# Reordering the attention score blocks, value groups and max handling in the per-step schedule

A Trainium2 kernel in raw Bass, reviewed for correctness before it was run.

## The reference

~~~python
import numpy as np
import jax
import jax.numpy as jnp
def _softmax(x, axis=-1):
    return jax.nn.softmax(x, axis=axis)
def _gelu(x):
    return jax.nn.gelu(x, approximate=True)
def _silu(x):
    return jax.nn.silu(x)
def _sigmoid(x):
    return jax.nn.sigmoid(x)
def _layernorm(x, axis=-1, eps=1e-05):
    m = jnp.mean(x, axis=axis, keepdims=True)
    v = jnp.var(x, axis=axis, keepdims=True)
    return (x - m) / jnp.sqrt(v + eps)
def _scatter_add(tgt, idx, src, axis=0):
    return tgt.at[idx].add(src)
def _segment_sum(src, seg, n):
    return jax.ops.segment_sum(src, seg, n)
kernel_name = 'mk_seq_preln_d1_jaxref_r4_3ef11b'
def setup_inputs(seed: int=0):
    np.random.seed(seed)
    _w = jnp.asarray
    def _L0_attn_setup():
        import jax, jax.numpy as jnp
        import numpy as np
        HIDDEN = 1024
        NUM_HEADS = 32
        HEAD_DIM = HIDDEN // NUM_HEADS
        B, S = (2, 256)
        def _alibi_slopes(n):
            start = 2.0 ** (-2.0 ** (-(np.log2(n) - 3)))
            return np.array([start ** (i + 1) for i in range(n)], dtype=np.float32)
        key = jax.random.key(seed)
        k1, k2, k3, k4 = jax.random.split(key, 4)
        hidden_states = jax.random.normal(k1, (B, S, HIDDEN), jnp.float32)
        Wq = jax.random.normal(k2, (HIDDEN, HIDDEN), jnp.float32) * 0.02
        Wkv = jax.random.normal(k3, (HIDDEN, 2 * HEAD_DIM), jnp.float32) * 0.02
        Wo = jax.random.normal(k4, (HIDDEN, HIDDEN), jnp.float32) * 0.02
        return {'hidden_states': hidden_states, 'Wq': Wq, 'Wkv': Wkv, 'Wo': Wo}
    _L0_attn_in = _L0_attn_setup()
    def _L0_ffn_setup():
        import jax, jax.numpy as jnp
        import numpy as np
        IN_FEATURES = 1024
        def _dequantize(qweight, scale, zero_point):
            N, K_packed = qweight.shape
            groups = K_packed // 3
            p = qweight.reshape(N, groups, 3)
            v0 = p[:, :, 0] & 63
            v1 = p[:, :, 0] >> 6 & 63
            v2 = p[:, :, 1] & 63
            v3 = p[:, :, 2] & 63
            unpacked = jnp.stack([v0, v1, v2, v3], axis=2).reshape(N, groups * 4)
            unpacked = unpacked[:, :IN_FEATURES]
            return (unpacked.astype(jnp.float32) - zero_point) * scale
        key = jax.random.key(seed)
        k1, k2, k3, k4, k5 = jax.random.split(key, 5)
        x = jax.random.normal(k1, (8, 512, 1024), dtype=jnp.float32)
        qweight = jax.random.randint(k2, (1024, 768), 0, 1024, dtype=jnp.int32)
        weight_scale = jax.random.uniform(k3, (1024, 1), dtype=jnp.float32) * 0.02 + 0.001
        weight_zero_point = jax.random.uniform(k4, (1024, 1), dtype=jnp.float32) * 63.0
        bias = jax.random.normal(k5, (1024,), dtype=jnp.float32)
        return {'x': x, 'qweight': qweight, 'weight_scale': weight_scale, 'weight_zero_point': weight_zero_point, 'bias': bias}
    _L0_ffn_in = _L0_ffn_setup()
    _d = {'L0_attn_hidden_states': _L0_attn_in['hidden_states'], 'L0_attn_Wq': _L0_attn_in['Wq'], 'L0_attn_Wkv': _L0_attn_in['Wkv'], 'L0_attn_Wo': _L0_attn_in['Wo'], 'L0_ffn_qweight': _L0_ffn_in['qweight'], 'L0_ffn_weight_scale': _L0_ffn_in['weight_scale'], 'L0_ffn_weight_zero_point': _L0_ffn_in['weight_zero_point'], 'L0_ffn_bias': _L0_ffn_in['bias']}
    _x0 = _d['L0_attn_hidden_states']
    _d['L0_attn_hidden_states'] = jax.random.normal(jax.random.fold_in(jax.random.key(seed), 1), (4, 512, 1024), dtype=_x0.dtype)
    del _x0
    return _d
def reference(L0_attn_hidden_states, L0_attn_Wq, L0_attn_Wkv, L0_attn_Wo, L0_ffn_qweight, L0_ffn_weight_scale, L0_ffn_weight_zero_point, L0_ffn_bias):
    def _L0_attn_ref(hidden_states, Wq, Wkv, Wo):
        import jax, jax.numpy as jnp
        import numpy as np
        HIDDEN = 1024
        NUM_HEADS = 32
        HEAD_DIM = HIDDEN // NUM_HEADS
        B, S = (2, 256)
        def _alibi_slopes(n):
            start = 2.0 ** (-2.0 ** (-(np.log2(n) - 3)))
            return np.array([start ** (i + 1) for i in range(n)], dtype=np.float32)
        b, s, h = hidden_states.shape
        scale = HEAD_DIM ** (-0.5)
        q = (hidden_states @ Wq).reshape(b, s, NUM_HEADS, HEAD_DIM)
        kv = hidden_states @ Wkv
        k, v = (kv[..., :HEAD_DIM], kv[..., HEAD_DIM:])
        scores = jnp.einsum('bqhd,bkd->bhqk', q, k) * scale
        pos = jnp.arange(s)
        slopes = jnp.asarray(_alibi_slopes(NUM_HEADS))
        bias = slopes[:, None, None] * (pos[None, None, :] - pos[None, :, None]).astype(jnp.float32)
        causal = pos[None, :] <= pos[:, None]
        scores = jnp.where(causal[None, None], scores + bias[None], -jnp.inf)
        attn = jax.nn.softmax(scores, axis=-1)
        out = jnp.einsum('bhqk,bkd->bqhd', attn, v).reshape(b, s, h)
        return out @ Wo
    def _L0_ffn_ref(x, qweight, weight_scale, weight_zero_point, bias):
        import jax, jax.numpy as jnp
        import numpy as np
        IN_FEATURES = 1024
        def _dequantize(qweight, scale, zero_point):
            N, K_packed = qweight.shape
            groups = K_packed // 3
            p = qweight.reshape(N, groups, 3)
            v0 = p[:, :, 0] & 63
            v1 = p[:, :, 0] >> 6 & 63
            v2 = p[:, :, 1] & 63
            v3 = p[:, :, 2] & 63
            unpacked = jnp.stack([v0, v1, v2, v3], axis=2).reshape(N, groups * 4)
            unpacked = unpacked[:, :IN_FEATURES]
            return (unpacked.astype(jnp.float32) - zero_point) * scale
        w = _dequantize(qweight, weight_scale, weight_zero_point)
        return jnp.einsum('bsk,nk->bsn', x, w) + bias
    x = L0_attn_hidden_states
    x = x + _L0_attn_ref(_layernorm(x, axis=-1), L0_attn_Wq, L0_attn_Wkv, L0_attn_Wo)
    x = x + _L0_ffn_ref(_layernorm(x, axis=-1), L0_ffn_qweight, L0_ffn_weight_scale, L0_ffn_weight_zero_point, L0_ffn_bias)
    return x
_drawn_inputs = setup_inputs
def setup_inputs(seed=0):
    import zlib
    import numpy as np
    out = dict(_drawn_inputs(seed))
    spreads = {}
    factors = {}
    for name, (base, spread) in spreads.items():
        noise = np.random.default_rng([zlib.crc32(name.encode()), seed]).standard_normal(out[name].shape)
        drawn = base * np.exp(spread * noise) if base else spread * noise
        out[name] = jnp.asarray(drawn.astype(out[name].dtype))
    for name, factor in factors.items():
        out[name] = (out[name] * factor).astype(out[name].dtype)
    return out
~~~

## The kernel before

This version passed the check below.

Parts that the change does not touch are left out, as marked.

~~~python
from contextlib import ExitStack
import concourse.bass as bass
import numpy as np
from concourse import mybir
ALU = mybir.AluOpType
ACT = mybir.ActivationFunctionType
F32 = mybir.dt.float32
F32R = mybir.dt.float32r
BF16 = mybir.dt.bfloat16
I32 = mybir.dt.int32
P = 128
B, S, D = 4, 512, 1024
HEADS, HD = 32, 32
ROWS = B * S
CK = D // P
TPB = S // P
TILES = ROWS // P
GROUPS = HEADS // 4
EPS = 1e-5
LOWEST = -3.0e38
ABOVE = 40.0
SCALE = float(HD) ** -0.5
R_BIAS, R_MAX, R_END = 96, 98, 100
KB_LEN = tuple(S - P * kb for kb in range(4))
PT_COLS = sum(KB_LEN)
ADD_AT = 0
PT_AT = (384, 896, 1280, 1536)
PT_ROW = 1664
UNITS = tuple((kb, j, 1) for kb in (0, 1) for j in range(4)) + ((2, 0, 2), (2, 2, 2), (3, 0, 4))
NU = len(UNITS)
TURN_AT = 2
RING = NU + 1
UNITS_TO = (4, 8, 10, 11)
STEPS = GROUPS * B
HEADS_ALL = 4 * STEPS
AHEAD = 8
HALVES = 2 * CK
# ... lines 38 to 41 left out
def layer(nc, x, x_t, wq, wkv, wo, qweight_t, rows, kpos, slopes, out_t, qh_d, ql_d, ext_d, wi_d, inv_d, o_d, st_d):
    ctx = ExitStack()
    with ctx:
        def sem(name):
            return ctx.enter_context(nc.semaphore(name))
        def tensors(stack, side="left"):
            def sb(name, shape, dt=F32):
                return stack.enter_context(nc.sbuf_tensor(name, shape, dt, side=side))
# ... lines 50 to 120 left out
        p_s = ctx.enter_context(nc.psum_tensor("p_s", [P, 3, S], F32))
        p_st = ctx.enter_context(nc.psum_tensor("p_st", [P, 3, S], F32))
        p_o2 = ctx.enter_context(nc.psum_tensor("p_o2", [P, 2, S], F32))
        p_o, p_sum = p_o2[:, 0, :], p_o2[:, 1, :]
        p_q = (p_o, p_sum, p_s[:, 0, :], p_s[:, 1, :], p_s[:, 2, :])
        p_kv = p_st[:, 0, :]
        p_vt = p_st[:, 1, :].rearrange("p (i q) -> p i q", i=TPB)
        p_mean = p_st[:, 2, :]
        ring = [p_s[:, 0, :], p_s[:, 1, :], p_s[:, 2, :], p_st[:, 0, :], p_st[:, 1, :]]
        p_mean2, p_ysum, p_var = p_o, p_sum, p_st[:, 2, :]
        consts = sem("consts")
        xs_in = [sem(f"xs_in{c}") for c in range(CK)]
# ... lines 133 to 152 left out
        mx_clear = sem("mx_clear")
        s_done, max_done, mt_done, mh_done, ml_done = (sem(n) for n in ("s_done", "max_done", "mt_done", "mh_done", "ml_done"))
        st_done, exp_done, cut_done, add_done = sem("st_done"), sem("exp_done"), sem("cut_done"), sem("add_done")
        v_done, pv_done, o_taken, sums_taken, inv_done = (
# ... lines 157 to 162 left out
        x2_in = [[sem(f"x2_in{i}{h}") for h in range(2)] for i in range(2)]
        o_in = [sem(f"o_in{i}") for i in range(4)]
        inv_in = [sem(f"inv_in{i}") for i in range(2)]
        inv_1_in = [sem(f"inv_1_in{i}") for i in range(6)]
        o_norm, o_hi, o_lo = (sem(n) for n in ("o_norm", "o_hi", "o_lo"))
        tile_done, evicted = sem("tile_done"), sem("evicted")
        acc_done, pr_hi, pr_lo, summed = (sem(n) for n in ("acc_done", "pr_hi", "pr_lo", "summed"))
        centred, y_hi, y_lo, squared, sq_added = (sem(n) for n in ("centred", "y_hi", "y_lo", "squared", "sq_added"))
        ys_raw, dev_done, rstd_done, ysn_done = (sem(n) for n in ("ys_raw", "dev_done", "rstd_done", "ysn_done"))
        offset_done, pre_done, res_done = sem("offset_done"), sem("pre_done"), sem("res_done")
        first_pre = sem("first_pre")
        stored = [[sem(f"stored{i}{h}") for h in range(2)] for i in range(2)]
        LASTB = B - 1
        BY_ACT = (6, 7, 4, 5) + tuple(range(2 * TPB, TILES))
        IN_ORDER = tuple(range(TPB)) + BY_ACT
        APART = {6: qi[:, :].bitcast(F32), 7: qw[:, :].bitcast(F32)}
        CENTRE = {4: (0, 1), 5: (2, 3), 6: (4, 5), 7: (6, 7)}
        TURN_M = (2, 3, 3)
        UNPACK = {2: 0, 6: 1}
        EARLY = {3: (4, 0, 4), 4: (0, 4, 8), 5: (0, 12, 8), 6: (0, 20, 8), 7: (0, 28, 4)}
        TURN_IN = ((5, 3), (4, 0), (4, 0))
        x_rows = x.rearrange("b s d -> (b s) d")
        xt_v = x_t.rearrange("b c p q -> b p c q")
        qw_v = qweight_t.rearrange("(a p j) n -> a j p n", a=2, j=3)
        st_v = st_d.rearrange("b (i p) -> b i p", p=P)
        wi_v = wi_d.rearrange("m p e n -> p m e n")
        pair = (qt[:, 0, :], qt[:, 1, :], mean_b[:, :], rstd_b[:, 0, :])
        LATER = {6: (8,), 7: (9,)}
        WQ_ORDER = [u for c in range(CK) for u in (c,) + LATER.get(c, ())] + [10, 11, 12, 13, 14, 15]
        PHASES = (("o", 0), ("o", 1), ("f", 0), ("o", 2), ("f", 1), ("o", 3), ("f", 2), ("f", 3))
        MEAN, YSUM, SQUARES = range(3)
        OWN = 2
        SPILL_AT = (0, P, 3 * P, 6 * P)
        BANK, BANK_AT = (0, 0, 1, 2), (0, P, 0, 0)
        BANK_LAST = (1, 1, 2, 3)
        def xt(b, low):
            return (xt0 if b % 2 == 0 else xt1)[:, CK * low:CK * low + CK, :]
        def x_tile(T):
            return APART[T] if T in APART else xin[:, T % 3, :]
        def x_landed(T):
            if T in APART:
                return x_apart[T % 2], 16
            return x_in[T % 3], 16 * sum(i % 3 == T % 3 and i not in APART for i in range(T + 1))
        def bank(n):
            return n % 5 if n <= CK * LASTB else (n - CK * LASTB - 1) % 2
        def bank_before(n):
            return max((i for i in range(n) if bank(i) == bank(n)), default=-1)
        def qw_loads(e):
            return sum(i % 4 != 1 for i in range(e + 1))
        def scores_of(n):
            qb = n % 4
            return p_s[:, BANK[qb], BANK_AT[qb]:BANK_AT[qb] + (qb + 1) * P]
        def place(k):
            return k if k < TURN_AT else k + 1
        def turned_stats(b):
            return (p_st[:, 1, :] if b == 0 else p_mean)[0:2 * TPB, 0:P]
        def turned_max(s):
            return p_st[:, (TURN_AT if s > 0 else 2) % 3, 0:P]
        def wo_half(w, h):
            return ob[:, h % 4, :] if w is ob else w[:, h // 2, S * (h % 2):S * (h % 2) + S]
        def flat(ap):
            return ap.rearrange("p a n -> p (a n)")
        def tile_at(kind, t, m):
            return CK * PHASES.index((kind, t)) + m
        def o_part(k, low):
            return (o_b if k // CK == 1 else o_a)[:, k % CK, low, :]
        def y_part(t, m, low):
            return o_a[:, m, low, :] if t == B - 1 else (yl if low else yh)[:, m, :]
        def x2_part(t, m):
            return x2[t % 2][:, m, :]
        def own_place(k):
            return {CK: 0, CK + 1: 1, CK + 2: 2, CK + 3: 3, CK + 6: 4, CK + 7: 5}.get(k)
        def inv_turn(k):
            return k if k < CK else k - 4 if k < 2 * CK else k - 6
        def inv_at(k):
            return inv_b[:, inv_turn(k) % 2, :] if own_place(k) is None else inv_1[:, own_place(k), :]
        def inv_landed(k):
            if own_place(k) is not None:
                return inv_1_in[own_place(k)], 16
            return inv_in[inv_turn(k) % 2], 16 * (inv_turn(k) // 2) + 16
        def o_normal_at(k):
            return inv_at(k) if k // CK == 1 else ob[:, k % 4, :]
        def xc_at(t, m):
            k = CK * t + m
            return xc[:, k % 3, :] if t < B - 1 else (xc[:, 0, :], xc[:, 1, :], xc[:, 2, :], inv_b[:, 0, :], inv_b[:, 1, :],
                                                      ob[:, 3, :])[m % 6]
        def squares_of(t):
            return ysn[:, :] if t < B - 1 else ob[:, 2, :]
        def scaled_at(t, m):
            return xc[:, m % 3, :] if t < 2 else ob[:, m % 2, :]
        block = ctx.enter_context(nc.Block("layer"))
        @block.sync
        def _(sp):
            def load_wq(u):
                half, c = u // CK, u % CK
                at_least(sp, raw_in[c], 16 * half)
                sp.dma_start(raw[:, u, :], wq[half, c]).then_inc(raw_in[c], 16)
            def load_x(T):
                before = max((i for i in range(T) if i % 3 == T % 3 and i not in APART), default=-1)
                if T not in APART and before in BY_ACT:
                    sp.wait_ge(sq_done, BY_ACT.index(before) + 1)
                elif T not in APART:
                    at_least(sp, ln_stats, 2 * before + 2)
                sp.dma_start(x_tile(T), x_rows[T * P:(T + 1) * P, :]).then_inc(x_landed(T)[0], 16)
            def load_xs(b, c):
                at_least(sp, x_lo, CK * (b - 1) + c + 1)
                sp.dma_start(xs[:, c, :], x_t[b, c]).then_inc(xs_in[c], 16)
# ... lines 270 to 281 left out
            def load_codes(e):
                if e % 4 != 1:
                    at_least(sp, unpacked, e)
                    sp.wait_ge(sq_done, BY_ACT.index(7) + 1)
                    sp.dma_start(qw[:, :], qw_v[e // 4, max(e % 4 - 1, 0)]).then_inc(qw_in, 16)
            def project(b):
                more = b < LASTB
# ... lines 289 to 333 left out
            def store_max(s):
                sp.wait_ge(ml_done, s + 1)
                for r, src in enumerate((mh, ml)):
                    sp.dma_start(qst[s % 4][R_MAX + r:R_MAX + r + 1, :, :].bitcast(F32).rearrange("a j (t q) -> a (j t) q", t=4),
# ... lines 338 to 345 left out
            def attend(s):
# ... lines 347 to 351 left out
                if s == 1:
# ... lines 353 to 355 left out
                    sp.wait_ge(wt_out, 16 * 2 * B)
                if 1 <= s <= HALVES:
                    load_wo(s - 1)
                for k in range(CK):
# ... lines 360 to 388 left out
            def load_o(k):
                b, g = k // CK, k % CK
                if k < 4:
                    sp.wait_ge(wo_lo, HALVES)
                sp.wait_ge(o_out, 16 * k + 16)
                if CK + 4 <= k < 2 * CK:
                    sp.wait_ge(o_norm, k - 3)
                elif 2 * CK <= k < 2 * CK + 4:
                    sp.wait_ge(o_norm, 2 * CK)
                else:
                    at_least(sp, o_lo, k - 3)
                sp.dma_start(ob[:, k % 4, :], o_d[b, g]).then_inc(o_in[k % 4], 16)
            def load_inv(k):
                b, g = k // CK, k % CK
                sp.wait_ge(inv_out, 16 * (b + 1))
                if own_place(k) is not None:
                    sp.wait_ge(st_done, NU * (STEPS - 1 if own_place(k) < 4 else STEPS))
                elif 2 * CK <= k < 2 * CK + 2:
                    sp.wait_ge(o_lo, k - 3)
                else:
# ... lines 409 to 501 left out
        def _(pool):
# ... lines 503 to 533 left out
            def add_square(t, m):
# ... lines 535 to 537 left out
                if m > 1:
                    pool.wait_ge(sq_added, 7 * t + m - 1)
                elif t < LASTB:
                    at_least(pool, pre_done, CK * t)
                else:
# ... lines 543 to 560 left out
            pool.affine_select(out=own, in_=own, compare_op=ALU.is_ge, fill=LOWEST, base=0,
                               pattern=[[-1, P]], channel_multiplier=1).then_inc(consts, 1)
            for at in (0, 8):
                pool.memset(pick[:, at:at + 7], 0.0).then_inc(consts, 1)
            pool.memset(mr[:, 0, 0:TPB], 0.0).then_inc(consts, 1)
            for m in mx:
# ... lines 567 to 610 left out
        def _(pe):
# ... lines 612 to 630 left out
            def keys_values(b, c, low):
# ... lines 632 to 637 left out
                else:
# ... lines 639 to 641 left out
                    if c == CK - 1:
                        last.then_inc(kv_done, 1)
            def queries(b, m, c, what):
                n, cols = CK * b + m, slice(m * P, (m + 1) * P)
                dst, wh, wl = p_q[bank(n)], wqh[:, c, cols], wql[:, c, cols]
                if what < 2:
                    if c == 0 and what == 0:
                        at_least(pe, q_freed, bank_before(n) + 1)
                    if b == 0:
                        pe.wait_ge((wq_hi, wq_lo)[what], WQ_ORDER.index(CK * (m // 4) + c) + 1)
                    pe.matmul(dst, (wh, wl)[what], xt(b, 0)[:, c, :], start=(c == 0 and what == 0), stop=False)
                else:
                    last = pe.matmul(dst, wh, xt(b, 1)[:, c, :], start=False, stop=(c == CK - 1))
                    if c == CK - 1:
                        last.then_inc(q_done, 1)
            def turn_v(b):
                pe.wait_ge(kt_done, 4 * b + 4)
                if b == 0:
                    pe.wait_ge(st_taken, 1)
                at_least(pe, vst_done, b)
                for i in range(TPB):
                    last = pe.transpose(p_vt[:, i, :], kt[:, i * P:(i + 1) * P], ident[:, :])
                last.then_inc(vt_done, 1)
            def project(b):
                together = 4 if b == 0 else 2
                for c in range(CK):
                    if (b, c) != (0, 0):
                        keys_values(b, c, False)
                    else:
                        pe.wait_ge(x_hi, 1)
                    for what in range(2):
                        for m in range(together):
                            queries(b, m, c, what)
                        if (b, c, what) == (0, 0, 0):
                            keys_values(b, c, False)
                    keys_values(b, c, True)
                    for m in range(together):
                        queries(b, m, c, 2)
                    if b == 0 and c == 5:
                        turn_stats(0)
                for m in range(together, CK):
                    for c in range(CK):
                        for what in range(3):
                            queries(b, m, c, what)
                        if b == LASTB and m in EARLY and 0 <= c - EARLY[m][0] < EARLY[m][2]:
                            score(EARLY[m][1] + c - EARLY[m][0])
                        if b == LASTB and (m, c) == (6, 0):
                            turn_max(0)
                        if b == LASTB and (m, c) == (7, 5):
                            turn_max(1)
                        if b < LASTB and (m, c) == TURN_IN[b]:
                            turn_stats(b + 1)
                    if m == (7 if b == 0 else 4):
                        turn_v(b)
            def score(n):
                s, j, qb = n // 16, n // 4 % 4, n % 4
                b = s // GROUPS
                if n == 0:
                    pe.wait_ge(mx_clear, 2)
                    pe.wait_ge(q_freed, CK * LASTB + 1)
                    pe.wait_ge(kst_ext, B)
                    pe.wait_ge(k_done, 2)
                if n % 16 == 0:
                    pe.wait_ge(q_in[s % 4], 64 * (s // 4) + 64)
                if qb != 1:
                    at_least(pe, max_done, n - qb - 4 + BANK_LAST[qb] + 1)
                keys = (qb + 1) * P
                pe.matmul(scores_of(n), qst[s % 4][0:R_MAX, j, qb * P:(qb + 1) * P],
                          kst[0:R_MAX, b * S:b * S + keys], start=True, stop=True).then_inc(s_done, 1)
            def free_bank(s, at):
                before = RING * s + at - 3
                if before % RING == TURN_AT:
                    at_least(pe, ml_done, min(before // RING + 2, STEPS))
                elif before >= 0:
                    k = before % RING
                    pe.wait_ge(exp_done, NU * (before // RING) + (k if k < TURN_AT else k - 1) + 1)
            def turn_max(s):
                pe.wait_ge(max_done, 16 * s + 16)
                if s > 1:
                    free_bank(s - 1, TURN_AT)
                elif s == 1:
                    pe.wait_ge(ml_done, 1)
                pe.transpose(turned_max(s), mx[s % 2][:, :], ident[:, :]).then_inc(mt_done, 1)
            def score_t(s, k):
                kb, j, heads = UNITS[k]
                b = s // GROUPS
                if k == 0:
                    pe.wait_ge(m_in[s % 2], 32 * (s // 2) + 32)
                if s == 0 and k == 0:
                    pe.wait_ge(k_done, 2 * B)
                if s == 0 and k == 1:
                    pe.wait_ge(vst_done, B)
                free_bank(s, place(k))
                pe.matmul(p_st[:, place(k) % 3, 0:heads * KB_LEN[kb]], kst[0:R_END, b * S + kb * P:b * S + (kb + 1) * P],
                          qst[s % 4][0:R_END, j:j + heads, kb * P:S], start=True, stop=True).then_inc(st_done, 1)
            def values(s, kb):
                b = s // GROUPS
                if kb == 0:
                    at_least(pe, o_taken, s)
                    if s == 0:
                        pe.wait_ge(q_freed, CK * B)
                pe.wait_ge(cut_done, 4 * s + kb + 1)
                for h in range(4):
                    last = pe.matmul(p_o[32 * h:32 * h + 32, kb * P:S], vst[:, TPB * b + kb, :],
                                     pt[s % 2][:, h, PT_AT[kb]:PT_AT[kb] + KB_LEN[kb]], start=(kb == 0), stop=(kb == 3),
                                     tile_position=(0, 32 * h), skip_group_check=True)
                if kb == 3:
                    last.then_inc(v_done, 1)
            def totals(s, part):
                b, g = s // GROUPS, s % GROUPS
                if part == 0:
                    at_least(pe, sums_taken, 2 * b if g == 0 else 0)
                    pe.wait_ge(add_done, 2 * s + 2)
                at, to = ((ADD_AT, slice(0, S)), (PT_AT[3], slice(2 * P, 3 * P)))[part]
                for h in range(4):
                    last = pe.matmul(p_sum[32 * h:32 * h + 32, to], pick[:, 7 - g:39 - g],
                                     pt[s % 2][:, h, at:at + to.stop - to.start], start=(g == 0 and part == 0),
                                     stop=(g == GROUPS - 1 and part == 1), tile_position=(0, 32 * h), skip_group_check=True)
                if part == 1:
                    last.then_inc(pv_done, 1)
            ORDER = "xuxuxTGxuxuxuxuGuxuxxuuxGxu"
            GROUP = (((0,), ()), ((1, 2, 3), ()), ((), (0, 1)))
            FIRST_AT = {(STEPS - 2, 6): 0, (STEPS - 2, 10): 1, (STEPS - 1, 3): 2, (STEPS - 1, 6): 3, (STEPS - 1, 9): 4}
            def attend(s):
                n, units, groups = 4 * (4 * s + AHEAD), 0, 0
                for what in ORDER:
                    if what == "u":
                        score_t(s, units)
                        units += 1
                        if (s, units) in FIRST_AT:
                            first_tiles(FIRST_AT[s, units])
                    elif what == "x":
                        for _ in range(2 if n % 4 == 0 else 1):
                            if n < 4 * HEADS_ALL:
                                score(n)
                            n += 1
                    elif what == "T":
                        if 0 < s < STEPS - 1:
                            turn_max(s + 1)
                    else:
                        kbs, parts = GROUP[groups]
                        groups += 1
                        for kb in kbs if s > 0 else ():
                            values(s - 1, kb)
                        for part in parts if s > 0 else ():
                            totals(s - 1, part)
            def free_bank_of(u):
                at_least(pe, evicted, u - 4)
                if u == 0:
                    pe.wait_ge(max_done, 4 * HEADS_ALL)
                    pe.wait_ge(wo_lo, HALVES)
                if u in (3, 4):
                    pe.wait_ge(exp_done, NU * STEPS)
            def out_part(t, m, c):
                u = tile_at("o", t, m)
                if c == 0:
                    free_bank_of(u)
                if m == 0:
                    pe.wait_ge(o_lo, CK * t + c + 1)
                cols = slice(m * P, (m + 1) * P)
                high, low = o_part(CK * t + c, 0), o_part(CK * t + c, 1)
                pe.matmul(ring[u % 5], woh[:, c, cols], high, start=(c == 0), stop=False)
                pe.matmul(ring[u % 5], wol[:, c, cols], high, start=False, stop=False)
                last = pe.matmul(ring[u % 5], woh[:, c, cols], low, start=False, stop=(c == CK - 1))
                if c == CK - 1:
                    last.then_inc(tile_done, 1)
                elif (t, m) == (1, CK - 1):
                    last.then_inc(wi_freed, 1)
            def first_tiles(c):
                for m in range(3):
                    out_part(0, m, c)
            def out_tile(t, m):
                for c in range(CK):
                    out_part(t, m, c)
            def ffn_tile(t, m):
                u = tile_at("f", t, m)
                free_bank_of(u)
                if t == 0:
                    pe.wait_ge(wi_in[m], 16)
                for c in range(CK):
                    if m == 0:
                        pe.wait_ge(y_lo, CK * t + c + 1)
                    pe.matmul(ring[u % 5], wi[:, m, c, :], y_part(t, c, 0), start=(c == 0), stop=False)
                    last = pe.matmul(ring[u % 5], wi[:, m, c, :], y_part(t, c, 1), start=False, stop=(c == CK - 1))
                last.then_inc(tile_done, 1)
# ... lines 827 to 894 left out
        def _(act):
# ... lines 896 to 981 left out
            def exponentials(s, k):
                kb, j, heads = UNITS[k]
                u = NU * s + k
                act.wait_ge(st_done, u + 1)
                if k == 0:
                    at_least(act, pv_done, s - 1)
                    if s == 0:
                        act.wait_ge(q_done, CK * B)
                act.activation(pt[s % 2][:, j:j + heads, PT_AT[kb]:PT_AT[kb] + KB_LEN[kb]],
                               p_st[:, place(k) % 3, 0:heads * KB_LEN[kb]].rearrange("p (j q) -> p j q", j=heads),
                               ACT.Exp).then_inc(exp_done, 1)
            def take_o(s):
# ... lines 994 to 1004 left out
            def attend(s):
                for k in range(NU):
                    if k == TURN_AT and 0 < s < STEPS - 1:
                        max_high(s + 1)
                    if (s, k) not in ((0, 0), (0, 1)):
# ... lines 1010 to 1012 left out
                    if k == 8 and s > 0:
                        take_o(s - 1)
                    if k == 9 and 0 <= s - 2 < HALVES:
                        wo_high(s - 2)
                    if k == 3 and s in (21, 23, 25, 27, 29):
# ... lines 1018 to 1031 left out
            def pair_high(t, i):
                at_least(act, summed, 3 * t + i)
                if i == MEAN:
                    act.wait_ge(acc_done, 7 * t + 7)
                elif i == YSUM:
                    act.wait_ge(ys_raw, t + 1)
                else:
                    act.wait_ge(sq_added, 7 * t + 7)
                act.copy(pr[:, 0, :], squares_of(t) if i == SQUARES else acc[:, :]).then_inc(pr_hi, 1)
            def y_high(t, m):
                k = CK * t + m
                if k == 0:
                    act.wait_ge(pv_done, STEPS)
                elif m == 0 and t < LASTB:
                    act.wait_ge(tile_done, tile_at("f", t - 1, CK - 1) + 1)
                elif m == 0:
                    act.wait_ge(tile_done, tile_at("o", LASTB, CK - 1) + 1)
                act.wait_ge(centred, k + 1)
# ... lines 1050 to 1136 left out
        def _(dve):
# ... lines 1138 to 1162 left out
            def wq_low(u):
                half, c = u // CK, u % CK
                dve.wait_ge(wq_hi, WQ_ORDER.index(u) + 1)
                at = (slice(None), c, slice(half * S, (half + 1) * S))
                dve.tensor_tensor(wql[at], raw[:, u, :], wqh[at], ALU.subtract).then_inc(wq_lo, 1)
            def unpack(e):
                dve.wait_ge(qw_in, 16 * qw_loads(e))
# ... lines 1170 to 1201 left out
                at_least(dve, q_out[m % 2], 32 * (n // 2))
                dve.tensor_tensor(ql[:, m % 2, :], qt[:, m % 2, :], qh[:, m % 2, :], ALU.subtract).then_inc(ql_done, 1)
            def project(b):
                more = b < LASTB
                for m in range(CK):
                    n = CK * b + m
                    if not more and m in EARLY:
                        for i in range(EARLY[m][2]):
                            maximum(EARLY[m][1] + i)
                            if m == 6 and i == 2:
                                max_low(0)
                    if not more and m == 7:
                        max_low(1)
                    if more and m == CK - 1:
                        for c in CENTRE[m]:
                            centre(b + 1, c)
                            x_low(b + 1, c - 1)
                        x_low(b + 1, CK - 1)
                    scaled_q(n)
                    ahead = more and m < CK - 1 and m in CENTRE and m not in UNPACK
                    if b == 0 and m == 1:
                        rstd(7)
                        rstd(4)
                        rstd(5)
                    elif m in UNPACK:
                        unpack(2 * b + UNPACK[m])
                    elif ahead:
                        centre(b + 1, CENTRE[m][0])
                    if n < CK * B - 1:
                        q_low(n)
                    if 0 < b < LASTB and m in (0, 1):
                        for t in (2 * m, 2 * m + 1):
                            rstd(4 * b + 4 + t)
                    if m == (3 if b == 0 else 1):
                        keys_values(b)
                    if more and m < CK - 1:
                        for c in CENTRE.get(m, ()):
                            if not (ahead and c == CENTRE[m][0]):
                                centre(b + 1, c)
                            if c > 0:
                                x_low(b + 1, c - 1)
            def maximum(n):
                s, j, qb = n // 16, n // 4 % 4, n % 4
                if n == 0:
                    dve.wait_ge(mx_clear, 2)
                if n % 16 == 0:
                    at_least(dve, mt_done, s - 1)
                at_least(dve, max_done, n - 3)
                if qb != 1:
                    dve.wait_ge(s_done, n + 2 if qb == 0 else n + 1)
                keys = (qb + 1) * P
                dve.tensor_tensor_reduce(spill[:, SPILL_AT[qb]:SPILL_AT[qb] + keys], scores_of(n),
                                         mask[:, S - keys:S], 1.0, LOWEST, ALU.add, ALU.max,
                                         mx[s % 2][:, n % 16:n % 16 + 1]).then_inc(max_done, 1)
            def max_low(s):
                dve.wait_ge(mh_done, s + 1)
                at_least(dve, m_in[s % 2], 32 * (s // 2))
                dve.scalar_tensor_tensor(out=ml[:, s % 2, :], in0=turned_max(s)[0:16, :], scalar=-1.0, in1=mh[:, s % 2, :],
                                         op0=ALU.mult, op1=ALU.subtract).then_inc(ml_done, 1)
            def invert(b, part):
                dve.wait_ge(sums_taken, 2 * b + 2)
                of = slice(part * 32, part * 32 + 32)
                dve.reciprocal(sums[:, of], sums[:, of]).then_inc(inv_done, 1)
            def wo_low(h):
                dve.wait_ge(wo_hi, h + 1)
                dve.tensor_tensor(wo_half(wol, h), wo_half(ob, h), wo_half(woh, h), ALU.subtract).then_inc(wo_lo, 1)
            def attend(s):
                first = 4 * (4 * s + AHEAD)
                for i in range(16):
                    if first + i < 4 * HEADS_ALL:
                        maximum(first + i)
                    if s == 0 and i == 11:
                        q_low(CK * B - 1)
                    if s == STEPS - 2 and i == 0:
                        o_normal(5)
                    if i == 3 and 0 < s < STEPS - 1:
                        max_low(s + 1)
                    if i % 4 == 1 and s > GROUPS and s % GROUPS in (2, 3, 4, 5):
                        invert(s // GROUPS - 1, 4 * (s % GROUPS - 2) + i // 4)
                    if i == 9 and 0 <= s - 3 < HALVES:
                        wo_low(s - 3)
                    if i == 9 and s in (20, 22, 24, 26, 28):
                        o_normal((s - 20) // 2)
                    if i == 9 and s in (21, 23, 25, 27, 29):
                        o_low((s - 21) // 2)
                    if s == STEPS - 2 and i == 4:
                        o_normal(6)
                        o_low(5)
                        o_low(6)
                        o_normal(7)
                    if s == STEPS - 1 and i == 0:
                        o_low(7)
                        for k in range(CK, CK + 6):
                            o_normal(k)
            def o_normal(k):
                dve.wait_ge(o_in[k % 4], 16 * (k // 4) + 16)
                dve.wait_ge(*inv_landed(k))
                dve.tensor_tensor(o_normal_at(k), ob[:, k % 4, :], inv_at(k), ALU.mult).then_inc(o_norm, 1)
            def o_low(k):
                dve.wait_ge(o_hi, k + 1)
                dve.tensor_tensor(o_part(k, 1), o_normal_at(k), o_part(k, 0), ALU.subtract).then_inc(o_lo, 1)
            def evict_o(t, m):
                u = tile_at("o", t, m)
                dve.wait_ge(x2_in[t % 2][m // 4], 16 * (t // 2) + 16)
                dve.wait_ge(tile_done, u + 1)
                dve.tensor_tensor(x2_part(t, m), x2_part(t, m), ring[u % 5], ALU.add).then_inc(evicted, 1)
            def pair_low(t, i):
                dve.wait_ge(pr_hi, 3 * t + i + 1)
                dve.tensor_tensor(pr[:, 1, :], squares_of(t) if i == SQUARES else acc[:, :], pr[:, 0, :],
                                  ALU.subtract).then_inc(pr_lo, 1)
            def centre2(t, m):
                k = CK * t + m
                dve.wait_ge(summed, 3 * t + MEAN + 1)
                if t == LASTB and m < 3:
                    dve.wait_ge(sq_added, 7 * t)
                elif t == LASTB and m < 6:
                    dve.wait_ge(o_lo, CK * B)
                elif t == LASTB:
                    dve.wait_ge(sq_added, 7 * t + max(m - 6, 1))
                elif k >= 3:
                    before = k - 3
                    dve.wait_ge(sq_added, 7 * (before // CK) + max(before % CK, 1))
                else:
                    dve.wait_ge(o_out, 16 * STEPS)
                if 0 < t and m < 3:
                    dve.wait_ge(res_done, CK * min(t, 2))
                dve.tensor_tensor(xc_at(t, m), x2_part(t, m), p_mean2, ALU.subtract).then_inc(centred, 1)
            def y_low(t, m):
                k = CK * t + m
                dve.wait_ge(y_hi, k + 1)
                dve.tensor_tensor(y_part(t, m, 1), xc_at(t, m), y_part(t, m, 0), ALU.subtract).then_inc(y_lo, 1)
            def sum_centred(t):
                dve.scalar_tensor_tensor(out=acc[:, :], in0=p_mean2, scalar=-float(CK), in1=acc[:, :],
# ... lines 1335 to 1381 left out
            def result(t, m):
                if t < LASTB:
                    dve.wait_ge(pre_done, CK * t + m + 1)
                elif m < OWN:
                    dve.wait_ge(first_pre, m + 1)
                else:
# ... lines 1388 to 1472 left out
def build(nc, x, x_t, wq, wkv, wo, qweight_t, rows, kpos, slopes, out_t):
    qh_d = nc.dram_tensor("qh_d", [B, CK, P, S], F32, kind="Internal").ap()
    ql_d = nc.dram_tensor("ql_d", [B, CK, P, S], F32, kind="Internal").ap()
    ext_d = nc.dram_tensor("ext_d", [2, HEADS * S], F32, kind="Internal").ap()
    wi_d = nc.dram_tensor("wi_d", [CK, P, CK, P], F32, kind="Internal").ap()
    inv_d = nc.dram_tensor("inv_d", [B, P, S], F32, kind="Internal").ap()
    o_d = nc.dram_tensor("o_d", [B, CK, P, S], F32, kind="Internal").ap()
    st_d = nc.dram_tensor("st_d", [B, 2 * S], F32, kind="Internal").ap()
# ... lines 1481 to 1492 left out
def kernel(L0_attn_hidden_states, L0_attn_Wq, L0_attn_Wkv, L0_attn_Wo, L0_ffn_qweight, L0_ffn_weight_scale,
# ... lines 1494 to 1509 left out
    for name, value in given.items():
        a = np.ascontiguousarray(value)
        arrays[f"in_{name}_dram"] = a
        args.append(nc.dram_tensor(f"in_{name}_dram", a.shape, mybir.dt.from_np(a.dtype), kind="ExternalInput").ap())
    out_t = nc.dram_tensor("out_dram", (B, CK, P, S), F32, kind="ExternalOutput").ap()
# ... lines 1515 to 1519 left out
~~~

## The change

The change replaces the tensor engine's per-step order with one built from whole heads. Block A writes query blocks 1 and 0 into their shared bank, B writes block 2 and C writes block 3, with the transposed-score units and four smaller value/total groups placed between them. A helper, `written(n)`, maps each score block to its place in the `s_done` count, so the vector engine's waits follow the new write order. The vector engine's side jobs (`max_low`, `wo_low`, `o_normal`, `o_low`) move two maxima later so that they meet their producers with less stalling.

~~~diff
--- before.py
+++ after.py
@@ -208,17 +208,19 @@
         def bank_before(n):
             return max((i for i in range(n) if bank(i) == bank(n)), default=-1)
         def qw_loads(e):
             return sum(i % 4 != 1 for i in range(e + 1))
+        def written(n):
+            return n + 1 if n < 32 or n % 4 > 1 else n + 2 if n % 4 == 0 else n
         def scores_of(n):
             qb = n % 4
             return p_s[:, BANK[qb], BANK_AT[qb]:BANK_AT[qb] + (qb + 1) * P]
         def place(k):
             return k if k < TURN_AT else k + 1
         def turned_stats(b):
             return (p_st[:, 1, :] if b == 0 else p_mean)[0:2 * TPB, 0:P]
         def turned_max(s):
-            return p_st[:, (TURN_AT if s > 0 else 2) % 3, 0:P]
+            return p_st[:, (TURN_AT if s > 1 else 2) % 3, 0:P]
         def wo_half(w, h):
             return ob[:, h % 4, :] if w is ob else w[:, h // 2, S * (h % 2):S * (h % 2) + S]
         def flat(ap):
             return ap.rearrange("p a n -> p (a n)")
@@ -700,18 +702,20 @@
                     pe.wait_ge(mx_clear, 2)
                     pe.wait_ge(q_freed, CK * LASTB + 1)
                     pe.wait_ge(kst_ext, B)
                     pe.wait_ge(k_done, 2)
-                if n % 16 == 0:
+                if written(n) % 16 == 1:
                     pe.wait_ge(q_in[s % 4], 64 * (s // 4) + 64)
-                if qb != 1:
+                if qb != (1 if n < 32 else 0):
                     at_least(pe, max_done, n - qb - 4 + BANK_LAST[qb] + 1)
                 keys = (qb + 1) * P
                 pe.matmul(scores_of(n), qst[s % 4][0:R_MAX, j, qb * P:(qb + 1) * P],
                           kst[0:R_MAX, b * S:b * S + keys], start=True, stop=True).then_inc(s_done, 1)
             def free_bank(s, at):
                 before = RING * s + at - 3
-                if before % RING == TURN_AT:
+                if (s, at) == (0, 2):
+                    pe.wait_ge(ml_done, 2)
+                elif before % RING == TURN_AT:
                     at_least(pe, ml_done, min(before // RING + 2, STEPS))
                 elif before >= 0:
                     k = before % RING
                     pe.wait_ge(exp_done, NU * (before // RING) + (k if k < TURN_AT else k - 1) + 1)
@@ -758,24 +762,25 @@
                                      pt[s % 2][:, h, at:at + to.stop - to.start], start=(g == 0 and part == 0),
                                      stop=(g == GROUPS - 1 and part == 1), tile_position=(0, 32 * h), skip_group_check=True)
                 if part == 1:
                     last.then_inc(pv_done, 1)
-            ORDER = "xuxuxTGxuxuxuxuGuxuxxuuxGxu"
-            GROUP = (((0,), ()), ((1, 2, 3), ()), ((), (0, 1)))
+            ORDER = "AGBuuCTAGBuuCuAGuBuCuAGuBuCu"
+            BLOCKS = {"A": (1, 0), "B": (2,), "C": (3,)}
+            GROUP = (((0,), ()), ((1,), ()), ((2, 3), ()), ((), (0, 1)))
             FIRST_AT = {(STEPS - 2, 6): 0, (STEPS - 2, 10): 1, (STEPS - 1, 3): 2, (STEPS - 1, 6): 3, (STEPS - 1, 9): 4}
             def attend(s):
-                n, units, groups = 4 * (4 * s + AHEAD), 0, 0
+                n, units, groups, heads = 4 * (4 * s + AHEAD), 0, 0, 0
                 for what in ORDER:
                     if what == "u":
                         score_t(s, units)
                         units += 1
                         if (s, units) in FIRST_AT:
                             first_tiles(FIRST_AT[s, units])
-                    elif what == "x":
-                        for _ in range(2 if n % 4 == 0 else 1):
+                    elif what in BLOCKS:
+                        for qb in BLOCKS[what]:
                             if n < 4 * HEADS_ALL:
-                                score(n)
-                            n += 1
+                                score(n + 4 * heads + qb)
+                        heads += what == "C"
                     elif what == "T":
                         if 0 < s < STEPS - 1:
                             turn_max(s + 1)
                     else:
@@ -1247,9 +1252,9 @@
                 if n % 16 == 0:
                     at_least(dve, mt_done, s - 1)
                 at_least(dve, max_done, n - 3)
                 if qb != 1:
-                    dve.wait_ge(s_done, n + 2 if qb == 0 else n + 1)
+                    dve.wait_ge(s_done, max(written(n), written(n + 1)) if qb == 0 else written(n))
                 keys = (qb + 1) * P
                 dve.tensor_tensor_reduce(spill[:, SPILL_AT[qb]:SPILL_AT[qb] + keys], scores_of(n),
                                          mask[:, S - keys:S], 1.0, LOWEST, ALU.add, ALU.max,
                                          mx[s % 2][:, n % 16:n % 16 + 1]).then_inc(max_done, 1)
@@ -1273,17 +1278,17 @@
                     if s == 0 and i == 11:
                         q_low(CK * B - 1)
                     if s == STEPS - 2 and i == 0:
                         o_normal(5)
-                    if i == 3 and 0 < s < STEPS - 1:
+                    if i == 5 and 0 < s < STEPS - 1:
                         max_low(s + 1)
                     if i % 4 == 1 and s > GROUPS and s % GROUPS in (2, 3, 4, 5):
                         invert(s // GROUPS - 1, 4 * (s % GROUPS - 2) + i // 4)
-                    if i == 9 and 0 <= s - 3 < HALVES:
+                    if i == 11 and 0 <= s - 3 < HALVES:
                         wo_low(s - 3)
-                    if i == 9 and s in (20, 22, 24, 26, 28):
+                    if i == 11 and s in (20, 22, 24, 26, 28):
                         o_normal((s - 20) // 2)
-                    if i == 9 and s in (21, 23, 25, 27, 29):
+                    if i == 11 and s in (21, 23, 25, 27, 29):
                         o_low((s - 21) // 2)
                     if s == STEPS - 2 and i == 4:
                         o_normal(6)
                         o_low(5)
~~~

## The check

The check is the build for the chip, then a run in the instruction-level simulator with its race detector on. The run must end, and the outputs must be finite and agree with the reference within bounds. The ways it can end:

A. it passes
B. a data race: two accesses to the same memory (SBUF, PSUM or DRAM) that nothing orders, a PSUM bank conflict among them
C. a semaphore race: a wait that different increments can meet, or an increment or clear that is not ordered with a wait and can change what the wait sees
D. deadlock or hang: instructions wait on each other for ever, whether the build finds the cycle, the simulator stops, or the run times out
E. NaN or inf turns up in an output or on the way
F. wrong values: finite, but they differ from the reference by more than the check allows
G. a read of memory that was never written or still holds another tile's data, or an access out of bounds
H. the build refuses the kernel: no space, an operand or instruction that the hardware rules do not allow, or a check of the builder such as low-precision accumulation
I. the chip stops the program with an error

## The review, before the run

**Score order and `s_done`.** The projection scores n = 0..31 in sequence, since the `EARLY` ranges add up to 32. `attend` then issues 33, 32, 34, 35, 37, 36 and so on. `written` gives 33→33, 32→34, 34→35, 35→36, which matches the increments. The maximum of qb 0 waits for `max(written(n), written(n + 1))` = n+2, so both halves of bank 0 are written before the first read. Safe.

**Bank reuse in `p_s`.** For n ≥ 32, qb 1 goes first and waits for `max_done` ≥ n−3 = 4(h−1)+2, which covers both readers of bank 0 for the previous head. qb 0 follows in PE order. qb 2 and qb 3 need 4(h−1)+3 and 4(h−1)+4. At the seam, n = 33 needs 30, which is right. The PSUM page makes any two engines in one bank and quadrant an error; these waits exclude that here.

**`q_in`.** `written(n) % 16 == 1` selects n%16 = 0 below 32 and n%16 = 1 above. That is the first score of each step in both cases. Safe.

**Order string.** It holds four each of A, B and C, eleven u (NU = 11), four G for four `GROUP` entries, and one T after two units, matching `TURN_AT`. Scores stop after s = 29 on PE and DVE alike (16·29+32+15 = 511).

**Edits without effect.** `turned_max` still resolves to bank 2. `free_bank` is never called with (0, 2): `place` skips 2 and `turn_max` passes s−1 ≥ 1.

**Value groups.** `values(s-1, 0)` waits for `o_taken` ≥ s−1, met by ACT in step s−1. `cut_done` and `add_done` concern step s−1, whose units are all issued. `totals` now precedes the unit with index 8, where before ten units preceded it. At g = 0 it waits for `sums_taken`. If ACT takes the sums after its exponential 8 of that same step, this would be a cycle. That site is not shown, so it is a smaller doubt.

**`max_low`, ordinary steps.** It moves from i == 3 to i == 5. PE's unit 4 (place 5) waits for `ml_done` ≥ s+2. Blocks A1, B1 and C1 and units 2 and 3 do not need it, and DVE reaches i = 5 after A1. No cycle for s = 1..29.

**`max_low`, s = STEPS − 2 = 30: least trusted.** No maxima run here, so `i` only orders DVE's side jobs. Before, the sequence was `o_normal(5)`, `max_low(31)` at i == 3, then at i == 4 `o_normal(6)`, `o_low(5)`, `o_low(6)`, `o_normal(7)`. The line `if s == STEPS - 2 and i == 4:` stays, while `max_low` becomes `if i == 5 and 0 < s < STEPS - 1:`. So `max_low(31)` now runs after all four.

`o_low(5)` and `o_low(6)` wait for `o_hi` 6 and 7, which ACT increments between its exponentials. ACT's exponential 4 needs PE's unit 4 of step 30. That unit calls `free_bank(30, 5)`: before = 362, 362 % 12 = 2, so it waits for `ml_done` ≥ 32. Only `max_low(31)` supplies that.

If ACT makes the high part of tile 5 or 6 at k ≥ 4, the loop closes: DVE waits for ACT, ACT for PE, PE for DVE. The ACT lines for this step are left out. Earlier tiles use one copy per step at k == 3, so two or three copies in step 30 are likely spread over later units.

SP gives a second possible closure. `o_normal(7)` needs its `o` and inverse loads, and SP's in-order queue also contains `store_max(31)`, which waits for `ml_done` 32. If either load is queued behind it, that hangs too.

Placing those jobs at i == 4 had meaning only as "after `max_low`", and the new index reverses that order.

**Later side jobs.** `wo_low` and `o_low` at i == 11 wait for ACT work at k ≤ 3 of that step or from the previous step. Safe.

**Numerics.** Operands and accumulation are unchanged; `values` still starts at kb 0 and stops at kb 3.

Chances: A 0.29, B 0.04, C 0.02, D 0.59, E 0.01, F 0.02, G 0.01, H 0.01, I 0.01.

Forecast: D.

## The result

The version deadlocked.

~~~text
DeadlockException: Deadlock detected!
simulate(): machine quiescent with 51 timeline(s) still parked — deadlock:
  core 0 I-10918: parked on SemWait { wait: SyncWait { sync_type: semaphore, id: 222, ant_name: Some("o_hi"), wait_mode: sem_ge_imm, wait_value: Some(7), wait_reg: None }, receive_overhead_ns: 7 }
  core 0 I-10920: parked on DeviceAcquire { device: Engine { engine: DVE, component: WAIT_STAGE }, role: OTHER, parts: DeviceParts { mask: 65535, mode: 0 } }
  core 0 I-1423: parked on SemWait { wait: SyncWait { sync_type: semaphore, id: 177, ant_name: Some("exp_done"), wait_mode: sem_ge_imm, wait_value: Some(338), wait_reg: None }, receive_overhead_ns: 35 }
  core 0 I-1425: parked on DeviceAcquire { device: Engine { engine: Pool, component: WAIT_STAGE }, role: OTHER, parts: DeviceParts { mask: 65535, mode: 0 } }
  core 0 I-1427: parked on DeviceAcquire { device: Engine { engine: Pool, component: WAIT_STAGE }, role: OTHER, parts: DeviceParts { mask: 65535, mode: 0 } }
  core 0 I-1429: parked on DeviceAcquire { device: Engine { engine: Pool, component: WAIT_STAGE }, role: OTHER, parts: DeviceParts { mask: 65535, mode: 0 } }
  core 0 I-1431: parked on DeviceAcquire { device: Engine { engine: Pool, component: WAIT_STAGE }, role: OTHER, parts: DeviceParts { mask: 65535, mode: 0 } }
  core 0 I-5445: parked on DeviceAcquire { device: Engine { engine: PE, component: WAIT_STAGE }, role: OTHER, parts: DeviceParts { mask: 65535, mode: 0 } }
  core 0 I-5445: parked on SemWait { wait: SyncWait { sync_type: semaphore, id: 175, ant_name: Some("ml_done"), wait_mode: sem_ge_imm, wait_value: Some(32), wait_reg: None }, receive_overhead_ns: 29 }
  core 0 I-5447: parked on DeviceAcquire { device: Engine { engine: PE, component: WAIT_STAGE }, role: OTHER, parts: DeviceParts { mask: 65535, mode: 0 } }
  core 0 I-5448: parked on DeviceAcquire { device: Engine { engine: PE, component: WAIT_STAGE }, role: OTHER, parts: DeviceParts { mask: 65535, mode: 0 } }
  core 0 I-5449: parked on DeviceAcquire { device: Engine { engine: PE, component: WAIT_STAGE }, role: OTHER, parts: DeviceParts { mask: 65535, mode: 0 } }
  core 0 I-5450: parked on DeviceAcquire { device: Engine { engine: PE, component: WAIT_STAGE }, role: OTHER, parts: DeviceParts { mask: 65535, mode: 0 } }
  core 0 I-5452: parked on DeviceAcquire { device: Engine { engine: PE, component: WAIT_STAGE }, role: OTHER, parts: DeviceParts { mask: 65535, mode: 0 } }
  core 0 I-5453: parked on DeviceAcquire { device: Engine { engine: PE, component: WAIT_STAGE }, role: OTHER, parts: DeviceParts { mask: 65535, mode: 0 } }
[cut]
~~~

## The repair

A later version passed the same check. Against the failing version:

~~~diff
--- before.py
+++ after.py
@@ -1273,19 +1273,19 @@
             def attend(s):
                 first = 4 * (4 * s + AHEAD)
                 for i in range(16):
                     if first + i < 4 * HEADS_ALL:
                         maximum(first + i)
                     if s == 0 and i == 11:
                         q_low(CK * B - 1)
                     if s == STEPS - 2 and i == 0:
                         o_normal(5)
-                    if i == 5 and 0 < s < STEPS - 1:
+                    if i == 4 and 0 < s < STEPS - 1:
                         max_low(s + 1)
                     if i % 4 == 1 and s > GROUPS and s % GROUPS in (2, 3, 4, 5):
                         invert(s // GROUPS - 1, 4 * (s % GROUPS - 2) + i // 4)
                     if i == 11 and 0 <= s - 3 < HALVES:
                         wo_low(s - 3)
                     if i == 11 and s in (20, 22, 24, 26, 28):
                         o_normal((s - 20) // 2)
                     if i == 11 and s in (21, 23, 25, 27, 29):
                         o_low((s - 21) // 2)
~~~

## Why

**The fault.** In step s = 30 (`STEPS - 2`) one DVE job, `max_low(31)`, moved behind four others. The edit moved `max_low` with `if i == 5 and 0 < s < STEPS - 1:`. The block under `if s == STEPS - 2 and i == 4:` stayed where it was. In step 30, `first` is 4·(120 + 8) = 512 = `4 * HEADS_ALL`, so no maxima run there and `i` only orders these jobs. DVE's order became `o_normal(5)`, `o_normal(6)`, `o_low(5)`, `o_low(6)`, `o_normal(7)`, and only then `max_low(31)`.

**DVE.** `o_low(6)` waits with `dve.wait_ge(o_hi, k + 1)`, that is `o_hi` ≥ 7. This is the first parked entry in the message. Since `o_low(5)` stands ahead of it in the queue, `o_hi` had reached 6. `max_low(31)` is behind the parked wait.

**PE.** `ml_done` gets one increment per `max_low`. Two come in `project`, for steps 0 and 1. Steps s = 1..29 give `max_low(2)` to `max_low(30)`. That makes 31, so the 32nd can come only from `max_low(31)` in step 30.

Unit 4 of step 30 has place 5, and `free_bank(30, 5)` computes before = 12·30 + 5 − 3 = 362. 362 % 12 = 2 = `TURN_AT`, so it waits for `min(362 // 12 + 2, STEPS)` = 32. This is the parked `ml_done` wait with value 32. `free_bank(31, 5)` would ask for the same value, but PE cannot have passed unit 4 of step 30 without it.

**ACT.** Exponential 4 of step 30 waits for `st_done` of that PE unit, so `exp_done` can reach at most 11·30 + 4 = 334. The message shows a wait for `exp_done` ≥ 338 = 11·30 + 8, with other entries behind it on Pool. It agrees with exponentials stopped before unit 7.

The cycle is then: DVE at `o_low(6)` waits for ACT's seventh `o_hi`. ACT is held at an exponential that needs PE. PE at unit 4 waits for `max_low(31)`, which stands behind `o_low(6)` on DVE.

**What is inferred.** The ACT line that raises `o_hi` for tile 6 is left out, and the printed part of the message shows no wait that can be tied to ACT. That this raise sits behind exponential 4 of step 30 on ACT, there or later, is inferred from the two parked ends and from the repair; it is not read from code. The exact unit is not settled.

**The repair.** One line changes: `if i == 4 and 0 < s < STEPS - 1:`. Within trip i = 4 this test stands above the `s == STEPS - 2 and i == 4` block in the loop body, so `max_low(31)` runs before `o_normal(6)` and the two `o_low` calls. Its own waits are `mh_done` ≥ 32, raised by `max_high(31)` ahead of exponential 2 of step 30, and `m_in`. It does not wait for `o_hi`. PE's unit 4 can then go on, the exponentials follow, and `o_hi` reaches 7.

This cures the fault: the wait order has no cycle there any more, and no wait was loosened. The repaired version passed the check.

The new `ORDER`, `BLOCKS` and `GROUP`, the helper `written`, the changed `score` and `maximum` waits, and the moves from i == 9 to i == 11 all remain in the passing version. They did not cause this failure.

## On a chip

The fault would hang a chip too, because the cycle consists of semaphore waits in in-order engine streams and no timing can break it. The Trainium skill's "Debugging Trainium Hangs" page lists an unsatisfiable set of semaphore waits as a cause of kernel hangs; a run on a chip is not shown.

## The review in hindsight

The forecast was right, and so was the mechanism as far as the message shows it. The deciding step was to take s = 30, where `max_low` still runs but `i` carries no maxima, and write out DVE's side jobs in order: "So `max_low(31)` now runs after all four." Working out `free_bank(30, 5)` as before = 362 then gave the wait `ml_done` ≥ 32 that the tool printed, and naming "`o_hi` 6 and 7" gave the other parked end.

The second closure, through `o_normal(7)` and SP's `store_max(31)`, is not what stopped the run. DVE parked on `o_hi` ≥ 7, before `o_normal(7)`. It was offered only as a possibility. The smaller doubt about `totals` and `sums_taken` is closed by the repair, which keeps the new group order and passes.

## What to carry to other kernels

When a job inside a loop is moved to another trip index, look for other jobs pinned to an index between the old place and the new one: their order with the moved job has been reversed. Do this for the special first and last trips too, where the main work is absent and the index serves only to order side jobs. For each reversed pair, ask whether the job that now comes first waits on an engine that needs the one now behind it. An in-order engine can turn such a pair into a deadlock even when all increment counts are right.
